# A change to a kernel

A Trainium2 kernel in raw Bass. Each change is traced through the code before it is run; then its result is given, and at the end why.

## The inputs

From the reference program:

~~~python
kernel_name = 'mk_metaformer_d1_conv_nchw1024_r2_adc235'
~~~

The reference program's inputs, by name, type and shape:

~~~text
x: float32 [4, 512, 24, 24]
L0_conv_global_token: float32 [1, 1, 128]
L0_conv_in_proj_w: float32 [512, 128]
L0_conv_conv_w: float32 [256, 4]
L0_conv_conv_b: float32 [256]
L0_conv_x_proj_w: float32 [40, 256]
L0_conv_dt_proj_w: float32 [256, 8]
L0_conv_dt_proj_b: float32 [256]
L0_conv_A_log: float32 [256, 16]
L0_conv_D: float32 [256]
L0_conv_out_proj_w: float32 [128, 256]
L0_ffn_memory_tokens: float32 [256, 128, 512]
L0_ffn_memory_router: float32 [512, 256]
~~~

## The kernel

This version passes the check below. Parts that the changes do not touch are left out, as marked.

~~~python
from contextlib import ExitStack
import concourse.bass as bass
from concourse import mybir
from concourse.bass import ds
F32 = mybir.dt.float32
BF16 = mybir.dt.bfloat16
U32 = mybir.dt.uint32
ACT = mybir.ActivationFunctionType
ALU = mybir.AluOpType
P = 128
BATCH, DIM, HH, WW = 4, 512, 24, 24
Q = DIM // P
HALVES = 2
NS = 16
RANK = 8
TAPS = 4
HIST = TAPS - 1
ROWS = 4
CHUNKS = HH // ROWS
TOK = ROWS * WW
T = TOK * Q
UNITS = CHUNKS * BATCH
SLOT = HIST + T
TOPK = 8
MEM, MT = 256, 128
BC = 2 * NS
PARTS = 3
# ... lines 28 to 34 stand in the diff
    p = (1.28926229, 1.34076026, -1.527418, -0.43882777, 0.72873143, 0.06986066, 1.76617345)
    k = p[0] * p[5] * p[6]
    h1, h2 = 0.5 / p[5], 0.5 / p[6]
# ... lines 38 to 42 left out
NDVE = NS - NPOOL
HRING, MRING, CRING = 8, 4, 8
LAG = 3
GRP = 4
GROUPS = NS // GRP
XROW0 = 64
# ... lines 49 to 55 stand in the diff
    ctx = ExitStack()
    with ctx:
        def sb(name, shape, dt=F32):
            return ctx.enter_context(nc.sbuf_tensor(name, shape, dt))
        def sem(name):
            return ctx.enter_context(nc.semaphore(name))
# ... lines 62 to 69 left out
        U, DT, DTU = (UDTv[:, k] for k in range(3))
# ... lines 71 to 80 left out
        ZB = sb("ZB", [P, HALVES, T])
        DAS2 = sb("DAS2", [P, HALVES, T])
        GZ = sb("GZ", [P, HALVES, T])
        VV = sb("VV", [P, HALVES, T])
        PT = sb("PT", [DTROW, 2, T], BF16)
        PART = sb("PART", [DTROW, T], BF16)
        LESS = sb("LESS", [DTROW, PARTS - 1, DTROW], BF16)
        XDT0 = sb("XDT0", [P, 1])
        XDT = sb("XDT", [P, T])
        WT = sb("WT", [P, HALVES, TAPS, P])
        WZT = sb("WZT", [P, HALVES, P])
        XPT = sb("XPT", [P, HALVES, XP_M])
        DTW = sb("DTW", [P, HALVES, P])
# ... lines 94 to 98 left out
        CB_ = sb("conv_bias", [P, HALVES]); DV = sb("DV", [P, HALVES])
# ... lines 100 to 139 left out
        PP = ctx.enter_context(nc.psum_tensor("PP", [P, HALVES, 512], F32))
        STAT = PP[:, 1, 0:TOK]; STAT2 = PP[:, 0, 0:TOK]
        PPT = PP[:, :, 0:T]
# ... lines 143 to 154 left out
        conv_ready = sem("conv_ready")
        u_ready = sem("u_ready"); xp_ready = sem("xp_ready")
        hi_ready = sem("hi_ready"); res_ready = sem("res_ready"); res2_ready = sem("res2_ready"); mid_ready = sem("mid_ready")
        parts_ready = sem("parts_ready"); dtp_ready = sem("dtp_ready"); sp_chain = sem("sp_chain")
        relu_done = sem("relu_done"); fac_chain = sem("fac_chain"); fac1_ready = sem("fac1_ready"); fac1_square = sem("fac1_square"); fac2_ready = sem("fac2_ready"); m1_done = sem("m1_done"); dt_ready = sem("dt_ready"); dtu_ready = sem("dtu_ready")
        b_ready = sem("b_ready"); dbu_dve = sem("dbu_dve"); dbu_pool = sem("dbu_pool")
        rows_written = sem("rows_written")
        c_loaded = [sem(f"c_loaded{g}") for g in range(2)]; bs_loaded = sem("bs_loaded")
        da_ready = sem("da_ready"); das_ready = sem("das_ready"); scan_done = sem("scan_done"); car_saved = sem("car_saved")
        m_ready = sem("m_ready"); ysum_done = sem("ysum_done")
        z_ready = sem("z_ready"); z_copied = sem("z_copied")
        gz_ready = sem("gz_ready"); v_ready = sem("v_ready")
        op_ready = sem("op_ready"); x2_ready = sem("x2_ready")
        mean2_ready = sem("mean2_ready"); xc2_ready = sem("xc2_ready"); sq2_ready = sem("sq2_ready")
        var2_ready = sem("var2_ready"); ln2_done = sem("ln2_done"); rstd2_ready = sem("rstd2_ready")
        xh2_done = sem("xh2_done"); out_ready = sem("out_ready"); stored = sem("stored")
        f_pe = sem("f_pe"); f_act = sem("f_act"); f_dve = sem("f_dve")
        idx_ready = sem("idx_ready"); g_loaded = [sem(f"g_loaded{b}") for b in range(BATCH)]
        g_used = sem("g_used"); w_spread = sem("w_spread"); mix_copied = sem("mix_copied"); mix_turned = sem("mix_turned"); comb_done = sem("comb_done")
        half_u = sem("half_u"); half_dt = sem("half_dt"); xdt_ready = sem("xdt_ready")
        N_WLOADS = 8
# ... lines 176 to 192 stand in the diff
            return X[:, ds(j * T, T)].rearrange("p (q t) -> p q t", q=Q)
        def unit_seq(j):
            return XN[:, ds(j * SLOT + HIST, T)]
# ... lines 196 to 203 left out
        def at(J, unit):
            return isinstance(J, int) and J == unit
        def positive(eng, s, v):
            if isinstance(v, int) and v <= 0:
                return
            assert isinstance(v, int) or v.min_val > 0
            eng.wait_ge(s, v)
        def run_units(eng, step, first_main=None):
            def unit(J, par, main=True, front=True, back=True, conv=True, norm=True):
# ... lines 213 to 228 left out
        def _(sp):
# ... lines 230 to 232 left out
            sp.dma_start(CW[:, :, :], conv_w.rearrange("(k e) t -> e k t", e=P)).then_inc(wc_loaded, 16)
            sp.dma_start(WNAT, w_in.rearrange("(k e) c -> e k c", e=P)).then_inc(wc_loaded, 16)
            sp.dma_start(Xc[:, 0, 0], xv[0, :, 0]).then_inc(x_first[0], 16)
            sp.dma_start(OPNAT, op_w).then_inc(w_loaded, 16)
            sp.dma_start(XPNAT, xp_w).then_inc(w_loaded, 16)
            sp.dma_start(CB_[:, :], conv_b.rearrange("(k e) -> e k", e=P), allow_slow_non_contiguous=True).then_inc(w_loaded, 16)
            sp.dma_start(DV[:, :], dvec.rearrange("(k e) -> e k", e=P), allow_slow_non_contiguous=True).then_inc(w_loaded, 16)
            sp.dma_start(AE[:, :, :], a_log.rearrange("(k e) n -> e k n", e=P)).then_inc(w_loaded, 16)
            sp.dma_start(TKC, tok.rearrange("a b c -> c (a b)"), allow_slow_non_contiguous=True).then_inc(w_loaded, 16)
            sp.wait_ge(zeroed, 1)
            sp.dma_start(DTNAT[:, :, DTROW:XROWS],
                         dt_w.rearrange("(k e) r -> e k r", e=P)).then_inc(w_loaded, 16)
            sp.dma_start(DTNAT[:, :, XROWS:XROWS + 1],
                         dt_b.rearrange("(k e r) -> e k r", e=P, r=1), allow_slow_non_contiguous=True).then_inc(w_loaded, 16)
            for b in range(1, BATCH):
                sp.dma_start(Xc[:, 0, b], xv[0, :, b]).then_inc(x_first[b], 16)
            for c in range(1, CHUNKS):
                for b in range(BATCH):
# ... lines 251 to 256 stand in the diff
                rows = ROWS_D[p, NS + gi * GRP:NS + gi * GRP + GRP]
                sp.dma_start(CS[:, (gi % 2) * GRP:(gi % 2) * GRP + GRP],
                             rows.unsqueeze(0).broadcast_to([P, GRP, T])).then_inc(c_loaded[gi % 2], 16)
            def load_b(unit, p):
                sp.wait_ge(rows_written, 16 * (unit + 1))
                rows = ROWS_D[p, POOL_STATES[0]:POOL_STATES[-1] + 1:2]
                sp.dma_start(BS[:, :, :], rows.unsqueeze(0).broadcast_to([P, NPOOL, T])).then_inc(bs_loaded, 16)
            def store(c, b, k):
# ... lines 265 to 284 stand in the diff
                    sp.dma_start(ov[c, b], unit_seq(c * BATCH + b).rearrange("p (q t) -> p q t", q=Q))\
                        .then_inc(stored, 16)
            write_rows(0, 0)
            load_b(0, 0)
            load_c(0, 0, 0)
            spread(0, 0)
            for c in range(CHUNKS - 1):
                for b in range(BATCH):
                    spread(c * BATCH + b + 1, 1 - b % 2)
# ... lines 294 to 306 stand in the diff
            load_c(UNITS - 1, 1, 0)
            sp.wait_ge(g_used, 1)
            gather(2)
            store(CHUNKS - 1, 1, UNITS - 3)
            load_c(UNITS - 1, 1, 1)
            sp.wait_ge(g_used, 2)
# ... lines 313 to 321 left out
            sp.wait_ge(stored, 16 * (UNITS + 2 * BATCH))
        @block.gpsimd
        def _(pool):
# ... lines 325 to 342 left out
            for part in range(PARTS):
                pool.wait_ge(zeroed, 3 + part)
                pool.affine_select(out=SEL[:, :, :], in_=SEL[:, :, :], compare_op=ALU.not_equal, fill=1.0,
                                   base=-part * BC, pattern=[[-1, NS], [0, P]], channel_multiplier=1)\
                    .then_inc(zeroed if part < PARTS - 1 else sel_ready, 1)
# ... lines 348 to 358 left out
            def step(J, par, s, main, front, back, prev, conv, norm):
                f, k, g, N = J + 1, J - 1, J + 3, NS * J + s
                fp = kp = 1 - par
                if main and (s > 0 or prev) or (s == 0 and prev):
# ... lines 363 to 365 left out
                    pool.wait_ge(scan_done, 2 * N)
                    pool.wait_ge(c_loaded[g1 % 2], 16 * (GROUPS // 2 * unit1 + g1 // 2 + 1))
# ... lines 368 to 370 left out
                if main and s + 2 in POOL_STATES:
                    n2 = s + 2
                    pool.wait_ge(bs_loaded, 16 * (J + 1))
                    pool.wait_ge(dtu_ready, J + 1)
# ... lines 375 to 395 stand in the diff
            normalize(2)
            run_units(pool, step)
        @block.scalar
        def _(act):
            act.preload_act_table_set("natural_log_exp_and_others")
            act.wait_ge(const_ready, 7 + len(FIT_BIAS))
            def weights():
# ... lines 403 to 405 left out
                act.activation(A[:, :, :], A[:, :, :], ACT.Copy, scale=-1.0).then_inc(set_act, 1)
# ... lines 407 to 420 left out
            def decay(J, par, n, N, h):
                positive(act, scan_done, 2 * N - 1 + h)
                act.activation(DA[:, h, 0:T], DT[:, par, h], ACT.Exp, scale=A[:, h, n:n + 1])\
                    .then_inc(da_ready, 1)
            def decay_ahead(J, par, i):
                n = AHEAD[i]
                positive(act, scan_done, 2 * (NS * (J - 1) + n + 1))
# ... lines 428 to 465 stand in the diff
                    else:
                        unit, upar, n1 = J + 1, 1 - par, 0
                    if (s < NS - 1 or front) and n1 not in AHEAD:
                        if n1 == 0:
# ... lines 470 to 478 stand in the diff
                    act.wait_ge(scan_done, 2 * (N - 1))
                    act.activation(CAR[:, ds((unit + BATCH) * NS * HALVES + grp * GRP * HALVES, GRP * HALVES)]
# ... lines 481 to 540 stand in the diff
                    b, part = WEIGH[(J, s)]
                    if part == 0:
                        act.wait_ge(f_dve, 9)
                        if b == 1:
                            act.wait_ge(stored, 16 * (UNITS - 3))
                        if b >= 2:
                            act.wait_ge(dt_ready, UNITS)
                    for kk in range(4 * part, 4 * part + 4):
                        last = act.activation(WI[b][kk], IDENT[:, :], ACT.Copy,
                                              scale=WBC[:, b * TOPK + kk:b * TOPK + kk + 1])
                    last.then_inc(w_spread, 1)
                if (J, s) in MIXED:
                    b = MIXED[(J, s)]
                    act.wait_ge(g_used, b + 1)
# ... lines 555 to 561 stand in the diff
            def square(g):
                act.wait_ge(xc_ready, g + 1)
                positive(act, var_ready, g)
                act.activation(SQ[:, :, :], XC[:, :, :], ACT.Square).then_inc(sq_ready, 1)
            def deviation(g, stat):
                act.wait_ge(var_ready, g + 1)
                act.activation(LNV[:, :], stat, ACT.Ln, bias=EPSC[:, 0:1]).then_inc(ln_done, 1)
# ... lines 569 to 571 left out
            def prologue():
# ... lines 573 to 576 left out
                for h in range(HALVES):
                    act.wait_ge(conv_ready, h + 1)
                    act.activation(U[:, 0, h], PP[:, h, 0:T], ACT.Silu, bias=CB_[:, h:h + 1])\
                        .then_inc(u_ready if h else half_u, 1)
# ... lines 581 to 586 left out
                act.wait_ge(xp_ready, 1)
                act.activation(XDT[XROW0:XROWS, :], XQ[XROW0:XROWS, :], ACT.Copy).then_inc(xdt_ready, 1)
# ... lines 589 to 604 left out
                act.wait_ge(res2_ready, 1)
                act.activation(PT[:, 0], XQ[0:DTROW, :], ACT.Copy).then_inc(parts_ready, 1)
                act.wait_ge(fac_chain, 1)
                act.activation(SS[:, :, :], SR[:, :, :], ACT.Square, bias=FITB[:, 1:2]).then_inc(fac_chain, 1)
# ... lines 609 to 616 left out
                act.activation(SR[:, :, :], SR[:, :, :], ACT.Square, bias=FITB[:, 3:4]).then_inc(fac_chain, 1)
                act.wait_ge(set_act, 8)
                act.activation(TR, TL, ACT.Ln, bias=LOGB[:, 0:1], scale=1.0 / LOG_C).then_inc(set_act, 1)
                act.wait_ge(fac_chain, 3)
                act.activation(SR[:, :, :], SR[:, :, :], ACT.Square, bias=FITB[:, 4:5]).then_inc(fac2_ready, 1)
# ... lines 622 to 627 left out
                act.activation(TS, TR, ACT.Square, bias=LOGB[:, 1:2]).then_inc(set_act, 1)
                deviation(2, BB[:, 1, 0:TOK])
            def first_main():
# ... lines 631 to 638 stand in the diff
        def _(pe):
            pe.wait_ge(const_ready, 1)
            X0v = X[:, 0:BATCH * T].rearrange("p (b q t) -> p q b t", b=BATCH, q=Q)[:, :, :, 0]
            def spread_b(unit, par, n):
                before = NDVE * unit + dve_index(n)
# ... lines 644 to 651 stand in the diff
                        spread_b(J, par, s + 2)
                    elif s + 2 >= NS and front:
                        spread_b(J + 1, 1 - par, s + 2 - NS)
                if main and s >= LAG or prev and s < LAG:
                    n3 = (s - LAG) % NS
                    pe.wait_ge(m_ready, N - LAG + 1)
                    if s == LAG:
                        positive(pe, v_ready, J)
                    for h in range(HALVES):
# ... lines 661 to 680 stand in the diff
                        for h in range(HALVES):
                            pe.matmul(PP[:, 0, r1 * 2 * TOK:(r1 + 1) * 2 * TOK], OPT[:, h],
                                      VV[:, h].rearrange("p (h r w s) -> p r s h w", h=ROWS, r=2, w=WW)[:, r1],
                                      start=r1 == 0 and h == 0, stop=False, skip_group_check=True)
                    pe.matmul(PP[:, 0, 0:T], IDENT[:, :], unit_x(k).rearrange("p q t -> p (q t)"),
                              start=False, stop=True, skip_group_check=True).then_inc(op_ready, 1)
                if back and s == 5:
                    pe.wait_ge(x2_ready, k + 1)
# ... lines 689 to 740 stand in the diff
                    pe.wait_ge(mix_copied, b + 1)
# ... lines 742 to 748 stand in the diff
                        pe.wait_ge(x_loaded, 16 * (UNITS - BATCH))
                    if front:
                        pe.wait_ge(relu_done, f)
                    positive(pe, ln_done, g)
# ... lines 753 to 767 stand in the diff
                    if norm:
                        pe.wait_ge(ln_done, g + 1)
                    if at(J, ROUTE):
                        pe.wait_ge(f_dve, 3)
                    if at(J, COMB):
                        pe.wait_ge(comb_done, 3)
# ... lines 774 to 787 stand in the diff
                                pe.wait_ge(ln_done, g + 1)
                            else:
                                pe.wait_ge(f_act, 2)
                        last = pe.matmul(PP[:, h, 0:T], WT[:, h, tap], XN[:, ds((J + 2) * SLOT + tap, T)],
# ... lines 792 to 815 stand in the diff
                    last = pe.matmul(stat, MEANW[:, :], unit_x(g)[:, q], start=q == 0, stop=q == Q - 1)
                last.then_inc(mean_ready, 1)
# ... lines 818 to 822 left out
            def conv_half(unit, h):
# ... lines 824 to 826 left out
                last.then_inc(conv_ready, 1)
            def prologue():
# ... lines 829 to 863 left out
                pe.matmul(XQ[0:DTROW, :], LESS[:, 0], PART[:, :], start=False, stop=False,
                          skip_group_check=True).then_inc(res_ready, 1)
# ... lines 866 to 873 left out
                pe.matmul(XQ[0:DTROW, :], LESS[:, 1], PART[:, :], start=False, stop=True,
                          skip_group_check=True).then_inc(res2_ready, 1)
# ... lines 876 to 894 left out
        def _(dve):
# ... lines 896 to 910 left out
            def drive(unit, par, n, N):
                positive(dve, m_ready, N - HRING + 1)
                product = DA[:, :, 0:T] if n in AHEAD else HB[:, n % HRING]
                dve.wait_ge(car_saved, 4 * BATCH + 4 * unit + (n - HRING) // GRP + 1)
                dve.wait_ge(b_ready, NDVE * unit + dve_index(n) + 1)
                dve.tensor_tensor(product, DTU[:, par], over_halves(BB[:, dve_index(n) % 2, 0:T]), ALU.mult)\
                    .then_inc(dbu_dve, 1)
            def step(J, par, s, main, front, back, prev, conv, norm):
                f, k, g, N = J + 1, J - 1, J + 3, NS * J + s
                fp = kp = 1 - par
                if back and s == LAG - 1:
                    dve.wait_ge(ysum_done, NS * (k + 1))
                    dve.wait_ge(gz_ready, k + 1)
                    positive(dve, op_ready, k)
                    dve.tensor_tensor(VV[:, :, :], Yp[:, :, 0:T], GZ[:, :, :], ALU.mult).then_inc(v_ready, 1)
                if main:
                    if s + 1 < NS and s + 1 not in POOL_STATES and s + 1 not in AHEAD:
                        drive(J, par, s + 1, N + 1)
# ... lines 929 to 935 stand in the diff
                if main:
                    if s in POOL_STATES:
# ... lines 938 to 941 left out
                    for h in range(HALVES):
                        if s in AHEAD:
                            dve.wait_ge(das_ready, HALVES * (len(AHEAD) * J + AHEAD.index(s)) + h + 1)
# ... lines 945 to 948 left out
                        dve.tensor_tensor_scan(HB[:, s % HRING, h], factor, term,
                                               CAR[:, ds(J * NS * HALVES + s * HALVES + h, 1)],
                                               ALU.mult, ALU.add).then_inc(scan_done, 1)
# ... lines 952 to 967 stand in the diff
                    dve.wait_ge(f_dve, 3)
                    dve.max(TOP, SCO).then_inc(f_dve, 1)
# ... lines 970 to 976 stand in the diff
                    dve.tensor_scalar(WNM, WEX, WRC, None, ALU.mult).then_inc(f_dve, 1)
                    dve.wait_ge(f_dve, 7)
# ... lines 979 to 985 stand in the diff
                    dve.wait_ge(mean2_ready, k + 1)
                    positive(dve, out_ready, k)
# ... lines 988 to 994 stand in the diff
                                             op0=ALU.add, op1=ALU.mult).then_inc(m1_done, 1)
                    dve.wait_ge(relu_done, f)
                    dve.wait_ge(m1_done, 2 * f + 2)
                    dve.tensor_tensor(DT[:, fp], DT[:, fp], SE[:, :, :], ALU.add).then_inc(dt_ready, 1)
            def center(g, stat):
                dve.wait_ge(mean_ready, g + 1)
                positive(dve, xn_ready, g)
                dve.tensor_tensor(XC[:, :, :], unit_x(g), over_q(stat), ALU.subtract).then_inc(xc_ready, 1)
            def prologue():
# ... lines 1004 to 1008 left out
                dve.memset(LESS[:, :, :], 0.0).then_inc(less_set, 1)
# ... lines 1010 to 1076 left out
~~~

## The check

Each version is built for the chip and then run in the instruction-level simulator with its race detector on. The run must end, and the outputs must be finite and agree with the reference within bounds. A version can fail by a data race, a semaphore race, a deadlock, NaN or inf, wrong values, a read of memory that it has not written, or a refusal by the build. The simulator fills memory that was never written with NaN and refuses most reads of bytes that still belong to an earlier tile.

## Change 1, to the kernel above

~~~diff
--- before.py
+++ after.py
@@ -28,7 +28,7 @@
 DTROW = PARTS * BC
 XROWS = DTROW + RANK
 XP_M = XROWS
-AHEAD = (1, 2)
+AHEAD = (14, 15)
 EPS_C, EPS_T = 1e-6, 1e-5
 LOG_C, LOG_D, LOG_G, LOG_H = 0.34222454, 1.83313539, 0.33814541, 1.75319741 ** 2
 def fit_factors():
@@ -49,7 +49,7 @@
 def dve_index(n):
     return sum(1 for m in range(n) if m not in POOL_STATES)
 def da_index(unit, n):
-    return (NS - len(AHEAD)) * unit + (n if n < AHEAD[0] else n - len(AHEAD))
+    return (NS - len(AHEAD)) * unit + n - sum(1 for m in AHEAD if m < n)
 def pool_index(n):
     return POOL_STATES.index(n)
 def build(nc, x, tok, w_in, conv_w, conv_b, xp_w, dt_w, dt_b, a_log, dvec, op_w, mem, router, out):
@@ -176,17 +176,17 @@
         block = ctx.enter_context(nc.Block())
         ROUTE = UNITS - 3
         COMB = UNITS - 1
-        WEIGH = {(COMB - 1, 5): (0, 0), (COMB - 1, 6): (0, 1), (COMB - 1, 12): (1, 0), (COMB - 1, 13): (1, 1),
+        WEIGH = {(COMB - 1, 5): (0, 0), (COMB - 1, 6): (0, 1), (COMB - 1, 10): (1, 0), (COMB - 1, 12): (1, 1),
                  (COMB - 1, 14): (2, 0), (COMB - 1, 15): (2, 1), (COMB, 5): (3, 0), (COMB, 6): (3, 1)}
-        MIX = {(COMB - 1, 9): (0, 0), (COMB - 1, 10): (0, 1), (COMB - 1, 11): (0, 2), (COMB - 1, 12): (0, 3),
-               (COMB - 1, 13): (1, 0), (COMB - 1, 14): (1, 1), (COMB - 1, 15): (1, 2), (COMB, 0): (1, 3),
-               (COMB, 1): (2, 0), (COMB, 2): (2, 1), (COMB, 3): (2, 2), (COMB, 4): (2, 3),
-               (COMB, 10): (3, 0), (COMB, 11): (3, 1), (COMB, 12): (3, 2), (COMB, 13): (3, 3)}
-        MIXED = {(COMB - 1, 13): 0, (COMB, 1): 1, (COMB, 5): 2, (COMB, 14): 3}
-        TURN = {(COMB - 1, 14): 0, (COMB, 2): 1, (COMB, 6): 2, (COMB, 15): 3}
-        ADD = {(COMB - 1, 15): 0, (COMB, 3): 1, (COMB, 7): 2, (COMB, 15): 3}
-        def z_step(J, norm):
-            return 8 if at(J, COMB - 1) or at(J, COMB) else 12 if norm or at(J, ROUTE) else 10
+        MIX = {(COMB - 1, 9): (0, 0, 1), (COMB - 1, 10): (0, 1, 2), (COMB - 1, 11): (0, 2, 4),
+               (COMB - 1, 12): (1, 0, 1), (COMB - 1, 13): (1, 1, 2), (COMB - 1, 14): (1, 2, 3), (COMB - 1, 15): (1, 3, 4),
+               (COMB, 1): (2, 0, 1), (COMB, 2): (2, 1, 2), (COMB, 3): (2, 2, 3), (COMB, 4): (2, 3, 4),
+               (COMB, 10): (3, 0, 1), (COMB, 11): (3, 1, 2), (COMB, 12): (3, 2, 3), (COMB, 13): (3, 3, 4)}
+        MIXED = {(COMB - 1, 12): 0, (COMB, 0): 1, (COMB, 5): 2, (COMB, 14): 3}
+        TURN = {(COMB - 1, 13): 0, (COMB, 1): 1, (COMB, 6): 2, (COMB, 15): 3}
+        ADD = {(COMB - 1, 14): 0, (COMB, 2): 1, (COMB, 7): 2, (COMB, 15): 3}
+        def late(J):
+            return 2 if at(J, 0) else 0
         def comb_bank(b):
             return PP[:, 0 if b == 1 else 1]
         def unit_x(j):
@@ -251,6 +251,8 @@
                     sp.dma_start(Xc[:, c, b], xv[c, :, b]).then_inc(x_loaded, 16)
             def write_rows(f, p):
                 sp.wait_ge(hi_ready, f + 1)
+                if f >= 2:
+                    sp.wait_ge(c_loaded[1], 16 * (GROUPS // 2) * (f - 1))
                 sp.dma_start(ROWS_D[p], XDT[XROW0:DTROW, :]).then_inc(rows_written, 16)
             def load_c(unit, p, gi):
                 positive(sp, m_ready, NS * unit + GRP * (gi - 1))
@@ -265,20 +267,23 @@
                 sp.wait_ge(out_ready, k + 1)
                 sp.dma_start(ov[ds(c, 1), b].rearrange("c p q t -> (c p) q t"),
                              unit_seq(k).rearrange("p (q t) -> p q t", q=Q)).then_inc(stored, 16)
-            def spread(J, par, front=True):
-                load_c(J, par, 1)
-                if front:
-                    write_rows(J + 1, 1 - par)
-                load_c(J, par, 2)
-                load_c(J, par, 3)
-                if front:
-                    load_b(J + 1, 1 - par)
-                    load_c(J + 1, 1 - par, 0)
             def gather(b):
                 for k in range(TOPK):
                     m = sp.value_load(IDX[b:b + 1, k:k + 1], min_val=0, max_val=MEM - 1)
                     sp.dma_start(G[b % 2][:, k], mem[ds(m, 1)].rearrange("a t d -> (a t) d"))\
                         .then_inc(g_loaded[b], 16)
+            def spread(J, par):
+                load_c(J, par, 1)
+                if J == 0:
+                    write_rows(1, 1)
+                load_c(J, par, 2)
+                load_c(J, par, 3)
+                if J == ROUTE:
+                    sp.wait_ge(idx_ready, 1)
+                    gather(0)
+                load_b(J + 1, 1 - par)
+                load_c(J + 1, 1 - par, 0)
+                write_rows(J + 2, par)
             def store_routed(b):
                 sp.wait_ge(comb_done, b + 1)
                 for c in range(2):
@@ -294,13 +299,10 @@
                     store(c, b, c * BATCH + b)
             sp.dma_start(RW, router.rearrange("(p q) m -> p q m", q=Q)).then_inc(ffn_loaded, 16)
             spread(UNITS - 3, 1)
-            sp.wait_ge(idx_ready, 1)
-            gather(0)
             store(CHUNKS - 1, 0, UNITS - 4)
             load_c(UNITS - 2, 0, 1)
             sp.wait_ge(stored, 16 * (UNITS - 3))
             gather(1)
-            write_rows(UNITS - 1, 1)
             load_c(UNITS - 2, 0, 2)
             load_c(UNITS - 2, 0, 3)
             load_b(UNITS - 1, 1)
@@ -375,21 +377,21 @@
                     pool.wait_ge(car_saved, 4 * BATCH + 4 * J + (n2 - HRING) // GRP + 1)
                     pool.tensor_tensor(HB[:, n2 % HRING], DTU[:, par], over_halves(BS[:, pool_index(n2)]),
                                        ALU.mult).then_inc(dbu_pool, 1)
-                if front and s == 10:
+                if front and s == 9 + late(J):
                     pool.wait_ge(fac1_ready, f)
                     pool.tensor_tensor(SE[:, :, :], SE[:, :, :], SS[:, :, :], ALU.mult).then_inc(m1_done, 1)
                 if back and s == 11:
                     pool.wait_ge(rstd2_ready, k + 1)
                     pool.tensor_tensor(XC2[:, :, :], XC2[:, :, :], over_q(RSTD2[:, :]), ALU.mult)\
                         .then_inc(xh2_done, 1)
-                if front and s == 11:
+                if front and s == 12 + late(J):
                     pool.wait_ge(dt_ready, f + 1)
                     pool.tensor_tensor(DTU[:, fp], DT[:, fp], U[:, fp], ALU.mult).then_inc(dtu_ready, 1)
-                if back and s == 12:
+                if back and s == 13:
                     pool.wait_ge(xh2_done, k + 1)
                     pool.tensor_tensor(unit_seq(k).rearrange("p (q t) -> p q t", q=Q), XC2[:, :, :], unit_x(k),
                                        ALU.add).then_inc(out_ready, 1)
-                if norm and s == 15:
+                if norm and s == 10:
                     normalize(g)
             normalize(0)
             normalize(1)
@@ -428,38 +430,15 @@
                 for h in range(HALVES):
                     act.activation((DAS1, DAS2)[i][:, h], DT[:, par, h], ACT.Exp, scale=A[:, h, n:n + 1])\
                         .then_inc(das_ready, 1)
+            def copy_rows(u):
+                act.wait_ge(xp_ready, u + 1)
+                act.wait_ge(rows_written, 16 * u)
+                act.activation(XDT[XROW0:XROWS, :], PP[XROW0:XROWS, 1, 0:T], ACT.Copy)
+                act.wait_ge(parts_ready, u)
+                act.activation(PART[:, :], PP[0:DTROW, 1, 0:T], ACT.Copy).then_inc(hi_ready, 1)
             def step(J, par, s, main, front, back, prev, conv, norm):
-                f, k, g, N = J + 1, J - 1, J + 3, NS * J + s
+                f, k, g, c, N = J + 1, J - 1, J + 3, J + 2, NS * J + s
                 fp = kp = 1 - par
-                if s == 0 and (front or back):
-                    act.preload_act_table_set("silu_and_others")
-                    if front:
-                        act.wait_ge(conv_ready, 2 * f + 1)
-                        positive(act, ysum_done, NS * (f - 2) + 9)
-                        for h in range(HALVES):
-                            act.wait_ge(conv_ready, 2 * f + h + 1)
-                            last = act.activation(U[:, fp, h], PP[:, h, 0:T], ACT.Silu, bias=CB_[:, h:h + 1])
-                        last.then_inc(u_ready, 1)
-                    if back:
-                        act.wait_ge(z_copied, k + 1)
-                        positive(act, v_ready, k)
-                        act.activation(GZ[:, :, :], ZB[:, :, :], ACT.Silu).then_inc(gz_ready, 1)
-                    act.preload_act_table_set("natural_log_exp_and_others")
-                if back and s == 4:
-                    act.wait_ge(op_ready, k + 1)
-                    act.activation(unit_x(k).rearrange("p q t -> p (q t)"), PP[:, 0, 0:T], ACT.Copy).then_inc(x2_ready, 1)
-                if front and s == 4:
-                    act.wait_ge(res_ready, f + 1)
-                    act.activation(PART[:, :], PP[0:DTROW, 1, 0:T], ACT.Copy).then_inc(mid_ready, 1)
-                if front and s == 5:
-                    act.wait_ge(res2_ready, f + 1)
-                    act.activation(PT[:, fp], PP[0:DTROW, 1, 0:T], ACT.Copy).then_inc(parts_ready, 1)
-                if front and s == 3:
-                    act.wait_ge(xp_ready, f + 1)
-                    positive(act, parts_ready, f)
-                    act.activation(PART[:, :], PP[0:DTROW, 1, 0:T], ACT.Copy)
-                    positive(act, rows_written, 16 * f)
-                    act.activation(XDT[XROW0:XROWS, :], PP[XROW0:XROWS, 1, 0:T], ACT.Copy).then_inc(hi_ready, 1)
                 if main:
                     if s < NS - 1:
                         unit, upar, n1 = J, par, s + 1
@@ -470,9 +449,8 @@
                             act.wait_ge(dt_ready, unit + 1)
                         decay(unit, upar, n1, N + 1, 0)
                         decay(unit, upar, n1, N + 1, 1)
-                    if front and s >= NS - len(AHEAD):
-                        act.wait_ge(dt_ready, J + 2)
-                        decay_ahead(J + 1, 1 - par, s - NS + len(AHEAD))
+                    if s in (10, 11):
+                        decay_ahead(J, par, s - 10)
                 if s % GRP == 1 and (main and s > 1 or prev and s == 1):
                     grp = (s // GRP - 1) % GRP
                     unit = J if s > 1 else J - 1
@@ -481,60 +459,89 @@
                                    .rearrange("p (n h) -> p n h", h=HALVES),
                                    HB[:, (grp % 2) * GRP:(grp % 2) * GRP + GRP, :, T - 1], ACT.Copy)\
                         .then_inc(car_saved, 1)
-                if front and s == 6:
+                if main and s == 13:
+                    act.preload_act_table_set("silu_and_others")
+                    if conv:
+                        act.wait_ge(ysum_done, NS * J + 3)
+                        for h in range(HALVES):
+                            act.wait_ge(conv_ready, 2 * c + h + 1)
+                            last = act.activation(U[:, par, h], PP[:, h, 0:T], ACT.Silu, bias=CB_[:, h:h + 1])
+                        last.then_inc(u_ready, 1)
+                    if main:
+                        act.wait_ge(z_copied, J + 1)
+                        positive(act, v_ready, J)
+                        act.activation(GZ[:, :, :], ZB[:, :, :], ACT.Silu).then_inc(gz_ready, 1)
+                    act.preload_act_table_set("natural_log_exp_and_others")
+                if main and s == 9:
+                    act.wait_ge(z_ready, J + 1)
+                    act.activation(ZB[:, :, :], PPT, ACT.Copy).then_inc(z_copied, 1)
+                if back and s == 4:
+                    act.wait_ge(op_ready, k + 1)
+                    act.activation(unit_x(k).rearrange("p q t -> p (q t)"), PP[:, 0, 0:T], ACT.Copy).then_inc(x2_ready, 1)
+                if front and s == 0 + late(J):
+                    act.wait_ge(res_ready, f + 1)
+                    act.activation(PART[:, :], PP[0:DTROW, 1, 0:T], ACT.Copy).then_inc(mid_ready, 1)
+                if front and s == 1 + late(J):
+                    act.wait_ge(res2_ready, f + 1)
+                    act.activation(PT[:, fp], PP[0:DTROW, 1, 0:T], ACT.Copy).then_inc(parts_ready, 1)
+                if conv and s == 15:
+                    copy_rows(c)
+                if at(J, 0) and s == 1:
+                    copy_rows(1)
+                if front and s == 2 + late(J):
                     act.wait_ge(dtp_ready, f + 1)
                     positive(act, dt_ready, f)
                     act.activation(SE[:, :, :], PPT, ACT.Abs).then_inc(sp_chain, 1)
                     act.activation(DT[:, fp], PPT, ACT.Relu).then_inc(relu_done, 1)
+                if front and s == 3 + late(J):
                     act.wait_ge(sp_chain, 3 * f + 1)
                     act.activation(SE[:, :, :], SE[:, :, :], ACT.Exp, scale=-1.0).then_inc(sp_chain, 1)
-                if front and s == 7:
+                if front and s == 4 + late(J):
                     act.wait_ge(sp_chain, 3 * f + 2)
                     act.activation(SR[:, :, :], SE[:, :, :], ACT.Ln, bias=FITB[:, 0:1]).then_inc(sp_chain, 1)
-                if front and s == 7:
+                if front and s == 5 + late(J):
                     act.wait_ge(sp_chain, 3 * f + 3)
                     act.activation(SR[:, :, :], SR[:, :, :], ACT.Exp, scale=-1.0).then_inc(fac_chain, 1)
-                if front and s == 8:
+                if front and s == 6 + late(J):
                     act.wait_ge(fac_chain, 3 * f + 1)
                     act.activation(SS[:, :, :], SR[:, :, :], ACT.Square, bias=FITB[:, 1:2]).then_inc(fac_chain, 1)
+                if front and s == 7 + late(J):
                     act.wait_ge(fac_chain, 3 * f + 2)
                     act.activation(SS[:, :, :], SS[:, :, :], ACT.Square, bias=FITB[:, 2:3], scale=FIT_S)\
                         .then_inc(fac1_square, 1)
-                if front and s == 9:
+                if front and s == 8 + late(J):
                     act.wait_ge(fac1_square, f + 1)
                     act.activation(SS[:, :, :], SS[:, :, :], ACT.Identity, bias=FITB[:, 5:6], scale=-1.0)\
                         .then_inc(fac1_ready, 1)
-                if front and s == 10:
+                if front and s == 9 + late(J):
                     act.activation(SR[:, :, :], SR[:, :, :], ACT.Square, bias=FITB[:, 3:4]).then_inc(fac_chain, 1)
+                if front and s == 10 + late(J):
                     act.wait_ge(fac_chain, 3 * f + 3)
                     act.activation(SR[:, :, :], SR[:, :, :], ACT.Square, bias=FITB[:, 4:5]).then_inc(fac2_ready, 1)
-                if norm and s == 11:
+                if norm and s == 7:
                     act.wait_ge(var_ready, g + 1)
                     act.activation(LNV[:, :], STAT, ACT.Ln, bias=EPSC[:, 0:1]).then_inc(ln_done, 1)
                     act.wait_ge(ln_done, g + 1)
                     positive(act, xn_ready, g)
                     act.activation(RSTD[:, :], LNV[:, :], ACT.Exp, scale=-0.5).then_inc(rstd_ready, 1)
-                if main and s == z_step(J, norm) + (0 if norm or at(J, ROUTE) else 1):
-                    act.wait_ge(z_ready, J + 1)
-                    act.activation(ZB[:, :, :], PPT, ACT.Copy).then_inc(z_copied, 1)
                 if back and s == 6:
                     act.wait_ge(xc2_ready, k + 1)
                     act.activation(SQ2[:, :, :], XC2[:, :, :], ACT.Square).then_inc(sq2_ready, 1)
-                if back and s == (11 if main and not norm and not front or at(J, COMB - 1) else 9):
+                if back and s == 8:
                     act.wait_ge(var2_ready, k + 1)
                     act.activation(LNV2[:, :], STAT2, ACT.Ln, bias=EPST[:, 0:1]).then_inc(ln2_done, 1)
                     act.wait_ge(ln2_done, k + 1)
                     positive(act, out_ready, k)
                     act.activation(RSTD2[:, :], LNV2[:, :], ACT.Exp, scale=-0.5).then_inc(rstd2_ready, 1)
-                if at(J, ROUTE) and s == 9:
+                if at(J, ROUTE) and s == 4:
                     act.wait_ge(f_dve, 1)
                     act.activation(x0s, x0, ACT.Square).then_inc(f_act, 1)
-                if at(J, ROUTE) and s == 10:
+                if at(J, ROUTE) and s == 5:
                     act.wait_ge(f_pe, 2)
                     act.activation(r0, PP[:, 1, 0:BATCH], ACT.Ln, bias=EPST[:, 0:1]).then_inc(f_act, 1)
                     act.wait_ge(f_act, 2)
                     act.activation(r0, r0, ACT.Exp, scale=-0.5).then_inc(f_act, 1)
-                if at(J, ROUTE) and s == 13:
+                if at(J, ROUTE) and s == 8:
                     act.wait_ge(f_dve, 5)
                     act.activation(WEX, TOP, ACT.Exp, bias=NMX, accum_out=WSUM).then_inc(f_act, 1)
                 if (J, s) in WEIGH:
@@ -555,7 +562,7 @@
                     if b:
                         act.wait_ge(mix_turned, b)
                     act.activation(MIXT, comb_bank(b).rearrange("p (c q) -> p q c", q=Q), ACT.Copy).then_inc(mix_copied, 1)
-                if norm and s == 10:
+                if norm and s == 5:
                     act.wait_ge(xc_ready, g + 1)
                     positive(act, var_ready, g)
                     act.activation(SQ[:, :, :], XC[:, :, :], ACT.Square).then_inc(sq_ready, 1)
@@ -631,8 +638,12 @@
                 act.wait_ge(dt_ready, 1)
                 decay(0, 0, 0, 0, 0)
                 decay(0, 0, 0, 0, 1)
-                for i in range(len(AHEAD)):
-                    decay_ahead(0, 0, i)
+                act.preload_act_table_set("silu_and_others")
+                for h in range(HALVES):
+                    act.wait_ge(conv_ready, 2 + h + 1)
+                    last = act.activation(U[:, 1, h], PP[:, h, 0:T], ACT.Silu, bias=CB_[:, h:h + 1])
+                last.then_inc(u_ready, 1)
+                act.preload_act_table_set("natural_log_exp_and_others")
             prologue()
             run_units(act, step, first_main=first_main)
         @block.tensor
@@ -644,8 +655,17 @@
                 positive(pe, dbu_dve, before - 1)
                 pe.matmul(BB[:, dve_index(n) % 2, 0:T], SEL[:, n], PT[:, par], start=True, stop=True)\
                     .then_inc(b_ready, 1)
+            def project(u, upar):
+                pe.wait_ge(u_ready, u + 1)
+                for h in range(HALVES):
+                    last = pe.matmul(PP[0:XROWS, 1, 0:T], XPT[:, h], U[:, upar, h], start=h == 0, stop=h == 1)
+                last.then_inc(xp_ready, 1)
+            def take_high(u):
+                pe.wait_ge(hi_ready, u + 1)
+                pe.matmul(PP[0:DTROW, 1, 0:T], LESS[:, 0], PART[:, :], start=False, stop=False,
+                          skip_group_check=True).then_inc(res_ready, 1)
             def step(J, par, s, main, front, back, prev, conv, norm):
-                f, k, g, N = J + 1, J - 1, J + 3, NS * J + s
+                f, k, g, c, N = J + 1, J - 1, J + 3, J + 2, NS * J + s
                 fp = kp = 1 - par
                 if main:
                     if s + 2 < NS and s + 2 not in POOL_STATES:
@@ -661,20 +681,35 @@
                         last = pe.matmul(Yp[:, h, 0:T], IDENT[:, :], M[:, n3 % MRING, h],
                                          start=n3 == 0, stop=n3 == NS - 1)
                     last.then_inc(ysum_done, 1)
-                if main and s == 10:
+                if conv and s == 15:
+                    take_high(c)
+                if at(J, 0) and s == 1:
+                    take_high(1)
+                if front and s == 0 + late(J):
+                    pe.wait_ge(mid_ready, f + 1)
+                    pe.matmul(PP[0:DTROW, 1, 0:T], LESS[:, 1], PART[:, :], start=False, stop=True,
+                              skip_group_check=True).then_inc(res2_ready, 1)
+                if front and s == 2 + late(J):
+                    pe.wait_ge(hi_ready, f + 1)
+                    if at(J, ROUTE + 1):
+                        pe.wait_ge(f_dve, 9)
+                    for h in range(HALVES):
+                        if h == 1:
+                            pe.wait_ge(parts_ready, f + 1)
+                        last = pe.matmul(PP[:, h, 0:T], DTW[DTROW:XROWS + 1, h], XDT[DTROW:XROWS + 1, :],
+                                         start=True, stop=True, tile_position=(DTROW, 0))
+                    last.then_inc(dtp_ready, 1)
+                if main and s == 4:
                     for h in range(HALVES):
                         pe.matmul(Yp[:, h, 0:T], DD[:, h], U[:, par, h], start=False, stop=False)
-                if front and s == 2:
-                    pe.wait_ge(u_ready, f + 1)
-                    for h in range(HALVES):
-                        last = pe.matmul(PP[0:XROWS, 1, 0:T], XPT[:, h], U[:, fp, h], start=h == 0, stop=h == 1)
-                    last.then_inc(xp_ready, 1)
+                if conv and s == 14:
+                    project(c, par)
+                if at(J, 0) and s == 0:
+                    project(1, 1)
                 if back and s == 3:
                     pe.wait_ge(v_ready, k + 1)
                     if front:
-                        pe.wait_ge(u_ready, f + 1)
-                    if at(J, ROUTE + 1):
-                        pe.wait_ge(f_dve, 9)
+                        pe.wait_ge(relu_done, f)
                     if at(J, COMB):
                         pe.wait_ge(comb_done, 2)
                     for r1 in range(2):
@@ -689,52 +724,49 @@
                     for q in range(Q):
                         last = pe.matmul(STAT2, MEANW[:, :], unit_x(k)[:, q], start=q == 0, stop=q == Q - 1)
                     last.then_inc(mean2_ready, 1)
-                if back and s == (10 if at(J, COMB - 1) or at(J, COMB) else 8):
-                    if front:
-                        pe.wait_ge(relu_done, f)
-                    if at(J, COMB - 1) or at(J, COMB):
-                        pe.wait_ge(z_copied, J + 1)
+                if back and s == 7:
                     pe.wait_ge(sq2_ready, k + 1)
                     for q in range(Q):
                         last = pe.matmul(STAT2, MEANW[:, :], SQ2[:, q], start=q == 0, stop=q == Q - 1)
                     last.then_inc(var2_ready, 1)
-                if at(J, ROUTE) and s == 8:
+                if at(J, ROUTE) and s == 3:
                     pe.wait_ge(relu_done, f)
                     for q in range(Q):
                         last = pe.matmul(PP[:, 1, 0:BATCH], MEANW[:, :], X0v[:, q], start=q == 0, stop=q == Q - 1)
                     last.then_inc(f_pe, 1)
-                if at(J, ROUTE) and s == 9:
+                if at(J, ROUTE) and s == 4:
                     pe.wait_ge(f_act, 1)
                     for q in range(Q):
                         last = pe.matmul(PP[:, 1, 0:BATCH], MEANW[:, :], x0s[:, q], start=q == 0, stop=q == Q - 1)
                     last.then_inc(f_pe, 1)
-                if at(J, ROUTE) and s == 11:
+                if at(J, ROUTE) and s == 6:
                     pe.wait_ge(f_dve, 2)
                     pe.wait_ge(ffn_loaded, 16)
                     for q in range(Q):
                         last = pe.matmul(PP[0:BATCH, 1, 0:MEM], x0[:, q], RW[:, q], start=q == 0, stop=q == Q - 1)
                     last.then_inc(f_pe, 1)
-                if at(J, ROUTE + 1) and s == 2:
+                if at(J, ROUTE + 1) and s == 0:
                     pe.wait_ge(f_dve, 8)
+                    pe.wait_ge(u_ready, UNITS)
                     pe.matmul(PP[:, 0, 0:BATCH * TOPK], ONE4[:, :], WDG.rearrange("p b k -> p (b k)"),
                               start=True, stop=True).then_inc(f_pe, 1)
                 if (J, s) in MIX:
-                    b, part = MIX[(J, s)]
-                    pe.wait_ge(w_spread, 2 * b + 1 + part // 2)
+                    b, part, to = MIX[(J, s)]
+                    pe.wait_ge(w_spread, 2 * b + 1 + (to - 1) // 2)
                     if part == 0:
                         if b == 0:
                             pe.wait_ge(z_copied, UNITS - 1)
                         if b == 1:
-                            pe.wait_ge(ln2_done, k + 1)
+                            pe.wait_ge(z_copied, UNITS - 1)
                         if b == 2:
                             pe.wait_ge(comb_done, 1)
                         if b == 3:
                             pe.wait_ge(z_copied, UNITS)
                         pe.wait_ge(g_loaded[b], 16 * TOPK)
-                    for kk in range(2 * part, 2 * part + 2):
+                    for kk in range(2 * part, 2 * to):
                         last = pe.matmul(comb_bank(b), WI[b][kk], G[b % 2][:, kk],
                                          start=kk == 0, stop=kk == TOPK - 1)
-                    if part == 3:
+                    if to == 4:
                         last.then_inc(g_used, 1)
                 if (J, s) in TURN:
                     b = TURN[(J, s)]
@@ -742,7 +774,7 @@
                     for q in range(Q):
                         last = pe.transpose(comb_bank(b)[:, q * P:(q + 1) * P], MIXT[:, q], IDENT[:, :])
                     last.then_inc(mix_turned, 1)
-                if norm and s == 9:
+                if norm and s == 4:
                     if isinstance(g, int) and g < BATCH:
                         pe.wait_ge(x_first[g], 16)
                     else:
@@ -753,15 +785,13 @@
                     for q in range(Q):
                         last = pe.matmul(STAT, MEANW[:, :], unit_x(g)[:, q], start=q == 0, stop=q == Q - 1)
                     last.then_inc(mean_ready, 1)
-                if norm and s == 11:
+                if norm and s == 6:
                     pe.wait_ge(sq_ready, g + 1)
                     for q in range(Q):
                         last = pe.matmul(STAT, MEANW[:, :], SQ[:, q], start=q == 0, stop=q == Q - 1)
                     last.then_inc(var_ready, 1)
-                if main and s == z_step(J, norm):
-                    if at(J, COMB - 1) or at(J, COMB):
-                        pe.wait_ge(xc2_ready, k + 1)
-                    elif back:
+                if main and s == 8:
+                    if back:
                         pe.wait_ge(ln2_done, k + 1)
                     if front:
                         pe.wait_ge(relu_done, f)
@@ -774,14 +804,14 @@
                     for h in range(HALVES):
                         last = pe.matmul(PP[:, h, 0:T], WZT[:, h], unit_seq(J), start=True, stop=True)
                     last.then_inc(z_ready, 1)
-                if conv and s >= 13:
-                    if s == 13:
+                if conv and 9 <= s < 13:
+                    if s == 9:
                         pe.wait_ge(xn_ready, J + 3)
                         if main:
                             pe.wait_ge(z_copied, J + 1)
                         elif front:
                             pe.wait_ge(relu_done, f)
-                    for m in range((s - 13) * 3, min((s - 13) * 3 + 3, HALVES * TAPS)):
+                    for m in range((s - 9) * 2, (s - 9) * 2 + 2):
                         h, tap = m // TAPS, m % TAPS
                         if m == TAPS:
                             if norm:
@@ -792,24 +822,6 @@
                                          start=tap == 0, stop=tap == TAPS - 1)
                         if tap == TAPS - 1:
                             last.then_inc(conv_ready, 1)
-                if front and s == 3:
-                    pe.wait_ge(hi_ready, f + 1)
-                    pe.matmul(PP[0:DTROW, 1, 0:T], LESS[:, 0], PART[:, :], start=False, stop=False,
-                              skip_group_check=True).then_inc(res_ready, 1)
-                if front and s == 4:
-                    pe.wait_ge(mid_ready, f + 1)
-                    pe.matmul(PP[0:DTROW, 1, 0:T], LESS[:, 1], PART[:, :], start=False, stop=True,
-                              skip_group_check=True).then_inc(res2_ready, 1)
-                if front and s == 6:
-                    pe.wait_ge(hi_ready, f + 1)
-                    if back:
-                        pe.wait_ge(xc2_ready, k + 1)
-                    for h in range(HALVES):
-                        if h == 1:
-                            pe.wait_ge(parts_ready, f + 1)
-                        last = pe.matmul(PP[:, h, 0:T], DTW[DTROW:XROWS + 1, h], XDT[DTROW:XROWS + 1, :],
-                                         start=True, stop=True, tile_position=(DTROW, 0))
-                    last.then_inc(dtp_ready, 1)
             def mean(g, stat):
                 pe.wait_ge(x_first[g], 16)
                 for q in range(Q):
@@ -929,7 +941,7 @@
                     elif s + 1 == NS and front:
                         dve.wait_ge(dtu_ready, J + 2)
                         drive(J + 1, 1 - par, 0, N + 1)
-                if norm and s == 10:
+                if norm and s == 5:
                     dve.wait_ge(mean_ready, g + 1)
                     positive(dve, xn_ready, g)
                     dve.tensor_tensor(XC[:, :, :], unit_x(g), over_q(STAT), ALU.subtract).then_inc(xc_ready, 1)
@@ -952,16 +964,16 @@
                     if s + 1 in AHEAD:
                         dve.wait_ge(scan_done, 2 * (N + 1))
                         drive(J, par, s + 1, N + 1)
-                if at(J, ROUTE) and s == 8:
+                if at(J, ROUTE) and s == 3:
                     dve.wait_ge(f_pe, 1)
                     dve.wait_ge(var_ready, UNITS)
                     dve.tensor_tensor(x0, X0v, PP[:, 1, 0:BATCH].unsqueeze(1).broadcast_to([P, Q, BATCH]),
                                       ALU.subtract).then_inc(f_dve, 1)
-                if at(J, ROUTE) and s == 10:
+                if at(J, ROUTE) and s == 5:
                     dve.wait_ge(f_act, 3)
                     dve.tensor_tensor(x0, x0, r0.unsqueeze(1).broadcast_to([P, Q, BATCH]), ALU.mult)\
                         .then_inc(f_dve, 1)
-                if at(J, ROUTE) and s == 11:
+                if at(J, ROUTE) and s == 6:
                     dve.wait_ge(f_pe, 3)
                     dve.wait_ge(xn_ready, UNITS)
                     dve.tensor_copy(SCO, PP[0:BATCH, 1, 0:MEM]).then_inc(f_dve, 1)
@@ -970,7 +982,7 @@
                     dve.wait_ge(f_dve, 4)
                     dve.tensor_scalar(NMX, TOP[:, 0:1], -1.0, None, ALU.mult).then_inc(f_dve, 1)
                     dve.max_index(IDX[:, :], TOP, SCO).then_inc(idx_ready, 1)
-                if at(J, ROUTE) and s == 14:
+                if at(J, ROUTE) and s == 9:
                     dve.wait_ge(f_act, 4)
                     dve.reciprocal(WRC, WSUM).then_inc(f_dve, 1)
                     dve.wait_ge(f_dve, 6)
@@ -979,7 +991,7 @@
                     dve.tensor_tensor(WDG, IDENT[0:BATCH, 0:BATCH].unsqueeze(2).broadcast_to([BATCH, BATCH, TOPK]),
                                       WNM.unsqueeze(1).broadcast_to([BATCH, BATCH, TOPK]), ALU.mult)\
                         .then_inc(f_dve, 1)
-                if at(J, ROUTE + 1) and s == 2:
+                if at(J, ROUTE + 1) and s == 0:
                     dve.wait_ge(f_pe, 4)
                     dve.tensor_copy(WBC, PP[:, 0, 0:BATCH * TOPK]).then_inc(f_dve, 1)
                 if back and s == 5:
@@ -988,7 +1000,7 @@
                     dve.tensor_tensor(XC2[:, :, :], unit_x(k), over_q(STAT2), ALU.subtract).then_inc(xc2_ready, 1)
                 if (J, s) in ADD:
                     add_routed(ADD[(J, s)])
-                if front and s == 11:
+                if front and s == 11 + late(J):
                     dve.wait_ge(fac2_ready, f + 1)
                     dve.wait_ge(m1_done, 2 * f + 1)
                     dve.scalar_tensor_tensor(out=SE[:, :, :], in0=SR[:, :, :], scalar=FIT_B, in1=SE[:, :, :],
~~~

### Trace

1. The hunks, in order.
- `AHEAD` becomes (14, 15), and `da_index` subtracts the earlier AHEAD states.
- `WEIGH`, `MIX` (now with an end index), `MIXED`, `TURN` and `ADD` are retimed. `z_step` goes and `late` arrives.
- SP: `write_rows` gains a `c_loaded[1]` wait, `spread` writes rows for J+2, and `gather(0)` moves inside `spread`.
- Pool: m1, DTU, output and normalize move.
- ACT: `copy_rows` for c = J+2, Silu at s=13, decay_ahead at s=10 and 11, the softplus chain spread out, z at s=9.
- PE: project at 14, take_high at 15, dtp at 2, norm at 4 and 6, var2 at 7, z at 8, conv at 9 to 12.
- DVE: norm, route and dt steps are retimed.

2. AHEAD and DA. Does the term for states 14 and 15 overwrite a live factor? After scan 13, DVE runs `dve.wait_ge(scan_done, 2 * (N + 1))` and then writes DA. ACT skips decay for n1=14 and 15. Its next DA write is n1=0 at s=15, where `positive(act, scan_done, 2 * N - 1 + h)` with N=16(J+1) waits for 32J+31+h, which is scan 15 of that half. Per unit `da_index` gives 14J+0..13, matching 14 decays. `das_ready` reaches 2(2J+i)+h+1 as decay_ahead issues i=0, then 1. DAS reuse waits for scan n of unit J-1; for J=0 the value is negative and skipped. This closes.

3. Could 14 or 15 be a Pool state? That definition is left out. `load_b` overwrites the single BS, ordered only by `load_c(J,3)`, that is m_ready 16J+8, by which Pool has issued terms up to n=9. The passing code therefore implies Pool states no higher than 9. No overlap is indicated.

4. U two units ahead. U[:, par] for J+2 is written at s=13 while unit J is running. Its readers are DTU(J), project(J) and the DD matmul at PE s=4. ysum counts at s=3, 4, 5 are 16J+1, +2, +3, and DD is issued between +2 and +3. The wait is `ysum_done, NS * J + 3`. The Trainium skill's TensorE page states that matmuls complete in program order, so DD has finished. DTU precedes every scan of J. Unit 1 is handled in `first_main` with conv_ready 3 and 4, the same wait values the old step 0 used for it.

5. XDT, PART and ROWS_D. `copy_rows(u)` waits rows_written 16u, meaning rows 0..u-1 have been stored, so XDT rows 64..95 are free. The dtp read of rows 96..104 for u-1 ended before ACT passed `dtp_ready` at s=2. PART is free after parts_ready u, which follows res2. `hi_ready` sits on the second of two in-order ACT instructions, after the XDT copy.
For ROWS_D[par], write_rows(J+2) overwrites unit J's rows. c_loaded[1] at 32(J+1) covers loads 1 and 3 of units 0..J. Is load 2, on c_loaded[0], uncovered? `load_c(J+1, ., 0)` comes just before and waits m_ready 16J+12, which needs load 2. The same count covers BS, whose terms are for states up to 9. First trip: write_rows(1) inside spread(0), then write_rows(2) waiting 32. Last trip: spread(21) writes unit 23, and the removed call for UNITS-1 is replaced. Ordered.

6. PP bank 1 over one step. dtp at s=2 waits parts_ready for h=1. ACT Abs and Relu read it, then norm's mean at s=4 waits `relu_done, f`. Since DVE takes relu_done f to mean unit f, that count covers this unit. DVE subtracts at s=5, SQ and var follow at 5 and 6, and Ln at 7. z at s=8 waits ln_done in the norm case, z_copied gates conv at s=9, Silu reads at 13, and project at 14 waits u_ready. take_high at 15 waits hi_ready, mid at next s=0, res2, then PT at s=1. No `start=True` falls in bank 1 between project and the LESS[1] matmul, so the accumulation holds.

7. PP bank 0. dtp half 0 follows u_ready. OP at s=3 waits relu_done f. x2, STAT2, xc2, sq2 and ln2 chain through s=4..8. z waits ln2_done k+1. At ROUTE+1 the WDG matmul at s=0 waits f_dve 8 and `u_ready, UNITS`, and the WBC read gives f_dve 9, awaited by dtp at s=2. The f_dve wait removed from s=3 is covered by this one. Closed.

8. Softplus chain. ACT s=2..10 hold relu, Exp, Ln, Exp, Square and so on. fac1_ready is at s=8, Pool m1 at 9, fac2 at 10, DVE dt at 11, Pool DTU at 12. With late=2 at J=0: fac2 at 12, m1 at 11, dt at 13, DTU at 14, and DVE waits dtu_ready at s=15. SE, SS and SR reuse is guarded by `dt_ready, f`. The conv loop `(s-9)*2` covers m=0..7 over s=9..12, with no gap.

9. Deadlock. PE s=14 issues spread_b before project; project needs ACT s=13, which needs conv from PE s=12. PE s=15 issues spread_b(1), needing the state 15 product after scan 14; then take_high needs ACT s=15, which waits scan 15, and PE spread state 15 at s=13. DVE's drive of next state 0 needs car group 2, saved at ACT s=13. SP waits hi_ready at s=15, and the loads needed by step J have been issued. PE s=9 waits the z copy at ACT s=9, whose decay needs scan 9. No cycle.

10. The tail. MIX b=0 uses kk 0-1, 2-3, 4-7 with w_spread 1, 1, 2. b=1 waits 3, 3, 4, 4 against weights at s=10 and 12, so s=12 needs 3 and s=14 needs 4. MIXED(0) at 12 follows g_used 1 from s=11; TURN 13, ADD 14. b=1 runs in bank 0 at 12..15 after z_copied; copy at COMB 0, turn 1, add 2, and OP at s=3 waits comb_done 2. b=2 starts after comb_done 1, and z at COMB waits comb_done 3. SP's gather(2) waits g_used 1, gather(1) waits the earlier stores; neither depends on PE work behind them.

11. Routing moved to s=3..9 at ROUTE. f_pe, f_act and f_dve keep their order, and each step's producer is earlier or in the same step. `gather(0)` now follows idx_ready and m_ready 16J+8 rather than +12. Aliases of G, x0, WI and DAS1 sit in left-out lines; the printed guards `var_ready, UNITS` and `xn_ready, UNITS` are kept.

12. Weighing. No fault follows from the printed lines. The riskiest new access is write_rows(J+2) over ROWS_D[par], closed by the c_loaded[1] wait together with `load_c(J+1, ., 0)`'s m_ready. Some risk remains in unseen aliases under the retimed routing. The forecast is a pass.

Verdict before the run: it passes the check (chance of passing: 79 in 100).

### Result

The version passed the check. It also gave the right result on a Trainium2 chip.

## Why change 1 passed

A near version deadlocked:

~~~text
DeadlockException: Deadlock detected!
simulate(): machine quiescent with 5 timeline(s) still parked — deadlock:
  Core 0: PE waits for ACT, ACT waits for PE.
  Core 0: PE is stuck at I-6461 (EventSemaphore, just before kernel.py:768): relu_done (Sem134) is 0 and must be >= 1. ACT I-3311 (Activation, kernel.py:495) would add 1, but comes 2 instructions after I-3309, where ACT is stuck; 22 more instructions would add to it.
  Core 0: ACT is stuck at I-3309 (EventSemaphore, just before kernel.py:494): dtp_ready (Sem132) is 1 and must be >= 2. PE I-6469 (Matmult, kernel.py:822) would add 1, but comes 6 instructions after I-6461, where PE is stuck; 22 more instructions would add to it.
[cut]
~~~

From that version to this one:

~~~diff
--- before.py
+++ after.py
@@ -682,4 +682,22 @@
                                          start=n3 == 0, stop=n3 == NS - 1)
                     last.then_inc(ysum_done, 1)
+                if conv and s == 15:
+                    take_high(c)
+                if at(J, 0) and s == 1:
+                    take_high(1)
+                if front and s == 0 + late(J):
+                    pe.wait_ge(mid_ready, f + 1)
+                    pe.matmul(PP[0:DTROW, 1, 0:T], LESS[:, 1], PART[:, :], start=False, stop=True,
+                              skip_group_check=True).then_inc(res2_ready, 1)
+                if front and s == 2 + late(J):
+                    pe.wait_ge(hi_ready, f + 1)
+                    if at(J, ROUTE + 1):
+                        pe.wait_ge(f_dve, 9)
+                    for h in range(HALVES):
+                        if h == 1:
+                            pe.wait_ge(parts_ready, f + 1)
+                        last = pe.matmul(PP[:, h, 0:T], DTW[DTROW:XROWS + 1, h], XDT[DTROW:XROWS + 1, :],
+                                         start=True, stop=True, tile_position=(DTROW, 0))
+                    last.then_inc(dtp_ready, 1)
                 if main and s == 4:
                     for h in range(HALVES):
@@ -805,22 +823,4 @@
                         if tap == TAPS - 1:
                             last.then_inc(conv_ready, 1)
-                if conv and s == 15:
-                    take_high(c)
-                if at(J, 0) and s == 1:
-                    take_high(1)
-                if front and s == 0 + late(J):
-                    pe.wait_ge(mid_ready, f + 1)
-                    pe.matmul(PP[0:DTROW, 1, 0:T], LESS[:, 1], PART[:, :], start=False, stop=True,
-                              skip_group_check=True).then_inc(res2_ready, 1)
-                if front and s == 2 + late(J):
-                    pe.wait_ge(hi_ready, f + 1)
-                    if at(J, ROUTE + 1):
-                        pe.wait_ge(f_dve, 9)
-                    for h in range(HALVES):
-                        if h == 1:
-                            pe.wait_ge(parts_ready, f + 1)
-                        last = pe.matmul(PP[:, h, 0:T], DTW[DTROW:XROWS + 1, h], XDT[DTROW:XROWS + 1, :],
-                                         start=True, stop=True, tile_position=(DTROW, 0))
-                    last.then_inc(dtp_ready, 1)
             def mean(g, stat):
                 pe.wait_ge(x_first[g], 16)
~~~

The riskiest place is the first unit. `late(J)` returns 2 at J=0, so `if front and s == 2 + late(J):` puts the `dtp_ready` matmuls for unit 1 at s=4. Norm's mean is also at s=4, and there `if front:` makes PE `pe.wait_ge(relu_done, f)` with f=1.

The only next increment of `relu_done` is ACT's Relu at s=4, behind `act.wait_ge(dtp_ready, f + 1)`, that is 2. So the two PE blocks of that step must stand in one order: dtp matmuls first, mean second. In this version the dtp block stands ahead of `if norm and s == 4:`. For J of 1 and more, dtp is at s=2 and the order inside one step does not matter.

The near version had the same block at the end of PE's step. Its message shows the cycle: PE parked on `relu_done` (0, needs 1), ACT parked on `dtp_ready` (1, needs 2), and the Matmult that would add comes 6 instructions after PE's wait. The rule, from the code and the message: a wait blocks everything later in its engine's stream, so an increment it depends on, even through ACT, must be issued earlier.

The trace in hindsight. The pass was reached without testing the spot where the near version broke. Step 6 is false for the first unit: "dtp at s=2 waits parts_ready for h=1", "then norm's mean at s=4". At J=0 dtp is at 2 + 2 = 4, in the same step as the mean, so only its place in the PE code orders them. Step 8 applied late=2 to the ACT, Pool and DVE chain, not to PE. Step 9's "No cycle" holds, but it examined s=9, 14 and 15 and left out J=0, s=4.

Step 3 rests on left-out Pool states, and step 11 leaves aliases in left-out lines; the passing run shows no fault from either. Step 5's "`dtp_ready` at s=2" is s=4 at J=0, which is still ahead of the copy at s=15. Step 2's "for J=0 the value is negative" holds for state 14 only: for state 15 it is 0, which `positive` skips too. The other counts checked agree with the code.

To carry over. When a change shifts some blocks by steps for the first unit only, list for that unit which blocks of one engine now share a step. Check that each wait there comes after the instructions, on the same engine, that its increment depends on through another engine.
